# A change to a kernel

A Trainium2 kernel in raw Bass. Each change is traced through the code before it is run; then its result is given, and at the end why.

## The inputs

From the reference program:

~~~python
kernel_name = 'mk_xattn_ffn_d1_seqx_r8_4abb95'
~~~

The reference program's inputs, by name, type and shape:

~~~text
x: float32 [8, 128, 256]
ctx_2048: float32 [8, 128, 256]
L0_xattn_ssm_kernel: float32 [16, 256]
L0_xattn_D: float32 [16]
L0_ffn_router_w: float32 [16, 256]
L0_ffn_router_bias: float32 [16]
L0_ffn_expert_gate_w: float32 [16, 128, 256]
L0_ffn_expert_up_w: float32 [16, 128, 256]
L0_ffn_expert_down_w: float32 [16, 256, 128]
L0_ffn_shared_gate_w: float32 [128, 256]
L0_ffn_shared_up_w: float32 [128, 256]
L0_ffn_shared_down_w: float32 [256, 128]
~~~

## The kernel

This version passes the check below.

~~~python
from contextlib import ExitStack
import concourse.bass as bass
from concourse import mybir
from concourse.alu_op_type import AluOpType as ALU
F32 = mybir.dt.float32
F32R = mybir.dt.float32r
ACT = mybir.ActivationFunctionType
AX_X = mybir.AxisListType.X
P = 128
B = 8
L = 256
CH = L // P
HEADS = 16
HD = 8
PAIRS = HD * (HD + 1) // 2
E = 16
TOPK = 4
F = 128
WE = 6 * P
GU = 4 * P
GROUPS = [4, 4]
NG = len(GROUPS)
NBM = max(GROUPS)
B0 = [sum(GROUPS[:g]) for g in range(NG)]
STEPS = E + 1
HB = 4
BLOCKS = HEADS // HB
POOL_TERMS = 2
WARM_UP = 44
KVJ = 2
KV0 = 4
BC = HB * HD
ROWS = (STEPS - 2) // 3
LOOP_E = 3
AFTER = 2 + LOOP_E * BLOCKS
RING = 3
EPS = 1e-5
SENT = -3.0e38
TAKEN = -1.0e38
SCW = E + TOPK
PAIR_AT = [sum(HD - e for e in range(d)) for d in range(HD)]
def build(nc, kpad, dskip, d_rows, ctx_t, x_nat, x_t, w_all, router_t, bias_rows, out_t):
    with ExitStack() as ctx:
        def sb(name, shape, dt=F32):
            return ctx.enter_context(nc.sbuf_tensor(name, shape, dt))
        def sem(name):
            return ctx.enter_context(nc.semaphore(name))
        krow = sb("krow", [HEADS, P + L])
        drow = sb("drow", [HEADS, 1])
        ctxT = sb("ctxT", [P, B * CH, P])
        xnat = sb("xnat", [P, B, L])
        x1T = sb("x1T", [P, B * CH, P])
        toep = sb("toep", [P, HEADS * L])
        toep_w = sb("toep_w", [P, HB, L])
        W = NBM * CH * PAIRS
        ZW = NBM * CH * BC
        kv = sb("kv", [P, 2, HB, W])
        Y = sb("Y", [P, 2, HB, W])
        Z = sb("Z", [P, 2, HD, ZW])
        qT = sb("qT", [P, B * CH, P])
        wraw = sb("wraw", [P, STEPS * WE])
        whi = sb("whi", [P, RING, WE], F32R)
        wlo = sb("wlo", [P, RING, WE], F32R)
        hn = sb("hn", [P, NBM, L])
        NTM = NBM * P
        hhi = sb("hhi", [P, 2, CH, NTM], F32R)
        hlo = sb("hlo", [P, 2, CH, NTM], F32R)
        sg = sb("sg", [P, NTM])
        tw = sb("tw", [P, NTM])
        av = sb("av", [P, RING, NTM])
        ahi = sb("ahi", [P, RING, NTM], F32R)
        alo = sb("alo", [P, RING, NTM], F32R)
        ident = sb("ident", [P, P])
        selcol = sb("selcol", [P, E])
        sel = sb("sel", [P, P], F32R)
        rraw = sb("rraw", [P, CH * E])
        rhi = sb("rhi", [P, CH * E], F32R)
        rlo = sb("rlo", [P, CH * E], F32R)
        bias = sb("bias", [P, E])
        stats = sb("stats", [P, NBM, 6])
        mv = sb("mv", [P, 2 * B, 2])
        veps = sb("veps", [P, 2 * B])
        mhalf = sb("mhalf", [P, B])
        rstd = sb("rstd", [P, 2 * B])
        nbias = sb("nbias", [P, 2 * B])
        score = sb("score", [P, NBM, E])
        choice = sb("choice", [P, NBM, SCW])
        left = sb("left", [P, NBM, SCW])
        top = sb("top", [P, NBM, 8])
        chosen = sb("chosen", [P, NBM, E])
        wts = sb("wts", [P, NBM, E])
        tot = sb("tot", [P, NBM])
        tinv = sb("tinv", [P, NBM])
        comb = sb("comb", [P, NBM, P], F32R)
        combT = sb("combT", [P, NTM], F32R)
        act_scratch = sb("act_scratch", [P, B])
        flip = sb("flip", [P, P])
        dcol = sb("dcol", [P, HEADS])
        acc = [ctx.enter_context(nc.psum_tensor(f"acc{c}", [P, 512], F32)) for c in range(CH)]
        G = ctx.enter_context(nc.psum_tensor("G", [P, 512], F32))
        U = ctx.enter_context(nc.psum_tensor("U", [P, 512], F32))
        CB = ctx.enter_context(nc.psum_tensor("CB", [P, 512], F32))
        C = [ctx.enter_context(nc.psum_tensor(f"C{i}", [P, 512], F32)) for i in range(3)]
        cw_dram = nc.dram_tensor("combine_rows", (NG, E, NTM), F32, kind="Internal")
        toep_dram = nc.dram_tensor("toep_rows", (HEADS, P + L), F32, kind="Internal")
        s_k = sem("kernel_rows_loaded")
        s_kd = sem("kernel_rows_with_d")
        s_kout = sem("kernel_rows_stored")
        s_toep0 = sem("toeplitz_block0_loaded")
        s_toep1 = sem("toeplitz_block1_loaded")
        s_toep = sem("toeplitz_rest_loaded")
        s_ddiag = sem("d_diagonals_ready")
        s_tdiag = sem("toeplitz_block0_with_d")
        s_ctx = [sem(f"ctx_loaded{g}") for g in range(NG)]
        s_x = [sem(f"x_loaded{g}") for g in range(NG)]
        s_xT = [sem(f"xT_loaded{g}") for g in range(NG)]
        s_dcol = sem("d_loaded")
        s_router = sem("router_loaded")
        s_bias = sem("bias_loaded")
        s_w = [sem(f"weights_loaded{i}") for i in range(3)]
        s_const = sem("constants_ready")
        s_cstep = sem("constants_step")
        s_cinit = sem("combine_buffers_filled")
        s_chain = sem("vector_chain")
        s_rhi = sem("router_hi")
        s_rlo = sem("router_lo")
        s_var = sem("variances_ready")
        s_rstd = sem("rstd_ready")
        s_nb = sem("norm_bias_ready")
        s_norm = sem("rows_normalised")
        s_qn = sem("query_rows_normalised")
        s_qtp = sem("queries_transposed")
        s_q = sem("queries_ready")
        s_q1 = sem("queries_second_half_ready")
        s_kv0 = sem("kv_block0_vector_part")
        s_kv = sem("kv_ready")
        s_tw = sem("block_toeplitz_ready")
        s_conv = sem("heads_convolved")
        s_y = sem("heads_evacuated")
        s_terms = sem("terms_formed")
        s_pterms = sem("pool_terms_formed")
        s_zp = sem("pool_terms_added")
        s_sum = sem("terms_sum_step")
        s_x1 = sem("attention_added")
        s_xn = sem("x1_transposed")
        s_htp = sem("h_transposed")
        s_hh = sem("h_hi")
        s_hl = sem("h_lo")
        s_lg = sem("logits_ready")
        s_sc = sem("scores_ready")
        s_cx = sem("combine_ready")
        s_ctp = sem("combine_transposed")
        s_comb = sem("combine_in_place")
        s_wgh = sem("gate_up_hi")
        s_wgl = sem("gate_up_lo")
        s_wdh = sem("down_hi")
        s_wdl = sem("down_lo")
        s_sel = sem("select_ready")
        s_spr = sem("combine_spread")
        s_cwt = sem("combine_rows_ready")
        s_cst = sem("combine_rows_stored")
        s_cw = [sem(f"combine_row_on_all_partitions{r}") for r in range(RING)]
        s_g = sem("gate_ready")
        s_u = sem("up_ready")
        s_silu = sem("silu_ready")
        s_t = sem("weighted_silu_ready")
        s_a = sem("act_ready")
        s_ah = sem("act_hi")
        s_al = sem("act_lo")
        s_acc = sem("group_accumulated")
        s_res = sem("result_ready")
        s_out = sem("result_stored")
        kdram = toep_dram.ap()
        block = ctx.enter_context(nc.Block())
        def gsl(g):
            return slice(B0[g] * CH, (B0[g] + GROUPS[g]) * CH)
        def lncols(i):
            return (4 * i, NBM) if i < 2 else (6 + i, 1) if i < 6 else (12, NBM)
        def wcols(s, first, n):
            return wraw[:, bass.ds(s * WE + first, n)]
        def toeplitz_rows(rows, h0, h1):
            return bass.AP(rows.tensor, rows.offset + h0 * (P + L) + 1, [[1, P], [P + L, h1 - h0], [1, L]])
        toep_h = toep[:, :].rearrange("p (h l) -> p h l", h=HEADS)
        d_diag = Z[:, 1, 0:2, :].rearrange("p e (h n) -> p (e h) n", n=P)
        def conv_bank(h):
            return (C[0], C[1], C[2], CB)[h]
        def idle_bank(h):
            return (CB, U)[h % 2]
        def xn_bank(k):
            return (G, U, C[1], C[2])[k]
        def x1_row(b):
            return C[b // 2][:, (b % 2) * L:(b % 2 + 1) * L]
        CW0 = 2 * E
        cw_rows = xnat[CW0:CW0 + E, B - 2:B, :].rearrange("p b l -> p (b l)")
        def cw_all(r):
            return xnat[:, 2 * r:2 * r + 2, :].rearrange("p b l -> p (b l)")
        x1_first = x1T[:, gsl(0), :].rearrange("p (k c) n -> p k c n", c=CH)
        def result_part(t, g, c):
            return t[:, gsl(g), :].rearrange("p (a c) n -> p c a n", c=CH)[:, c]
        def query_half(g, a):
            return qT[:, gsl(g), :].rearrange("p (a c) n -> p a (c n)", a=2)[:, a, :]
        TERMS = [(d, d, 0, d) for d in range(HD)] + [(d, HD - d, d, 0) for d in range(1, HD)]
        def terms(tt, g, k, buf, first, last):
            y = Y[:, buf].rearrange("p h (c n) -> p h c n", n=PAIRS)
            q = qT[:, gsl(g), bass.ds(k * BC, BC)].rearrange("p c (h i) -> p h c i", i=HD)
            z = Z[:, buf].rearrange("p e (c h j) -> p e h c j", h=HB, j=HD)
            for d, e, qi, zj in TERMS[first:last]:
                ins = tt(z[:, e, :, :, zj:zj + HD - d], y[:, :, :, PAIR_AT[d]:PAIR_AT[d] + HD - d],
                         q[:, :, :, qi:qi + HD - d], ALU.mult)
            return ins
        @block.sync
        def _(sp):
            sp.dma_start(xnat[:, 0:NBM, :], x_nat[0:NBM].rearrange("b p l -> p b l")).then_inc(s_x[0], 16)
            sp.dma_start(ctxT[:, gsl(0), :], ctx_t[:, gsl(0), :]).then_inc(s_ctx[0], 16)
            sp.dma_start(toep_h[:, 0:HB, :], toeplitz_rows(kpad, 0, HB)).then_inc(s_toep0, 16)
            sp.dma_start(xnat[:, NBM:B, :], x_nat[NBM:B].rearrange("b p l -> p b l")).then_inc(s_x[1], 16)
            sp.wait_ge(s_kd, 1)
            sp.dma_start(kdram, krow[:, :]).then_inc(s_kout, 16)
            sp.dma_start(x1T[:, gsl(0), :], x_t[:, gsl(0), :]).then_inc(s_xT[0], 16)
            sp.wait_ge(s_kout, 16)
            sp.dma_start(toep_h[:, HB:2 * HB, :], toeplitz_rows(kdram, HB, 2 * HB)).then_inc(s_toep1, 16)
            sp.dma_start(toep_h[:, 2 * HB:HEADS, :], toeplitz_rows(kdram, 2 * HB, HEADS)).then_inc(s_toep, 16)
            for i, (a, b) in enumerate(((0, 1), (1, 3), (3, STEPS))):
                if i == 2:
                    sp.dma_start(ctxT[:, gsl(1), :], ctx_t[:, gsl(1), :]).then_inc(s_ctx[1], 16)
                sp.dma_start(wraw[:, a * WE:b * WE], w_all[:, a * WE:b * WE]).then_inc(s_w[i], 16)
            sp.dma_start(x1T[:, gsl(1), :], x_t[:, gsl(1), :]).then_inc(s_xT[1], 16)
            def combine_row(g, e, r):
                row = cw_dram.ap()[g, bass.ds(e, 1), :].to_broadcast([P, NTM])
                sp.dma_start(cw_all(r), row).then_inc(s_cw[r], 16)
            for g in range(NG):
                n0 = g * STEPS
                sp.wait_ge(s_cwt, g + 1)
                sp.dma_start(cw_dram.ap()[g], cw_rows).then_inc(s_cst, 16)
                sp.wait_ge(s_cst, 16 * (g + 1))
                for s in range(2, 2 + RING):
                    if g:
                        sp.wait_ge(s_a, n0 + s - RING + 1)
                    combine_row(g, s - 1, (n0 + s) % RING)
                if g:
                    for c in range(CH):
                        sp.wait_ge(s_res, CH * (g - 1) + c + 1)
                        sp.dma_start(result_part(out_t, g - 1, c), result_part(x1T, g - 1, c)).then_inc(s_out, 16)
                with sp.Fori(0, (STEPS - 2 - RING) // RING) as k:
                    for j in range(RING):
                        s = 2 + RING + j
                        sp.wait_ge(s_a, k * RING + (n0 + s - RING + 1))
                        combine_row(g, k * RING + (s - 1), (n0 + s) % RING)
            for c in range(CH):
                sp.wait_ge(s_res, CH * (NG - 1) + c + 1)
                sp.dma_start(result_part(out_t, NG - 1, c), result_part(x1T, NG - 1, c)).then_inc(s_out, 16)
            sp.wait_ge(s_out, 16 * CH * NG)
        @block.gpsimd
        def _(pool):
            tt = nc.gpsimd.tensor_tensor
            def rsqrt(i):
                pool.wait_ge(s_var, i + 1)
                c, n = lncols(i)
                tt(rstd[:, c:c + n], veps[:, c:c + n], mhalf[:, 0:n], ALU.pow).then_inc(s_rstd, 1)
            def kv_block(g, k, buf, first=0, last=HD):
                x = ctxT[:, gsl(g), bass.ds(k * BC, BC)].rearrange("p c (h i) -> p h c i", i=HD)
                dst = kv[:, buf, :, :].rearrange("p h (c n) -> p h c n", n=PAIRS)
                for d in range(first, last):
                    ins = tt(dst[:, :, :, PAIR_AT[d]:PAIR_AT[d] + HD - d], x[:, :, :, 0:HD - d],
                             x[:, :, :, d:HD], ALU.mult)
                if last == HD:
                    ins.then_inc(s_kv, 1)
            def pool_terms(k):
                pool.wait_ge(s_y, HB * (k + 1))
                if k >= 2:
                    pool.wait_ge(s_x1, k - 1)
                terms(tt, 0, k, k % 2, HD, HD + POOL_TERMS).then_inc(s_pterms, 1)
            def add_half(k):
                pool.wait_ge(s_terms, k + 1)
                z = Z[:, k % 2]
                tt(z[:, 0:2, :], z[:, 0:2, :], z[:, 4:6, :], ALU.add).then_inc(s_zp, 1)
            def gate_up_lo(n, r, s):
                pool.wait_ge(s_wgh, n + 1)
                tt(wlo[:, r, 0:GU], wcols(s, 0, GU), whi[:, r, 0:GU].bitcast(F32), ALU.subtract).then_inc(s_wgl, 1)
            def act_lo(g, n, r):
                pool.wait_ge(s_ah, n + 1)
                nt = GROUPS[g] * P
                tt(alo[:, r, 0:nt], av[:, r, 0:nt], ahi[:, r, 0:nt].bitcast(F32), ALU.subtract).then_inc(s_al, 1)
            nc.gpsimd.memset(mhalf[:, :], -0.5).then_inc(s_cstep, 1)
            nc.gpsimd.memset(ident[:, :], 0.0).then_inc(s_cstep, 1)
            nc.gpsimd.memset(selcol[:, :], 0.0).then_inc(s_cstep, 1)
            nc.gpsimd.memset(flip[:, :], 0.0).then_inc(s_cstep, 1)
            pool.wait_ge(s_cstep, 4)
            nc.gpsimd.affine_select(out=flip[:, :], in_=flip[:, :], compare_op=ALU.not_equal, fill=1.0,
                                    base=1 - P, pattern=[[1, P]], channel_multiplier=1).then_inc(s_const, 1)
            nc.gpsimd.affine_select(out=ident[:, :], in_=ident[:, :], compare_op=ALU.not_equal, fill=1.0,
                                    base=0, pattern=[[-1, P]], channel_multiplier=1).then_inc(s_const, 1)
            nc.gpsimd.affine_select(out=selcol[:, :], in_=selcol[:, :], compare_op=ALU.not_equal, fill=1.0,
                                    base=0, pattern=[[-1, E]], channel_multiplier=1).then_inc(s_cstep, 1)
            pool.wait_ge(s_cstep, 5)
            nc.gpsimd.affine_select(out=selcol[:, :], in_=selcol[:, :], compare_op=ALU.not_equal, fill=1.0,
                                    base=-E, pattern=[[-1, E]], channel_multiplier=1).then_inc(s_const, 1)
            pool.wait_ge(s_ctx[0], 16)
            rsqrt(0)
            kv_block(0, 0, 0, KV0)
            kv_block(0, 1, 1)
            rsqrt(1)
            for k in range(2, BLOCKS):
                pool.wait_ge(s_conv, HB * (k - 1))
                kv_block(0, k, k % 2)
                if k == 2:
                    pool_terms(1)
            add_half(1)
            rsqrt(2)
            pool.wait_ge(s_ctx[1], 16)
            pool.wait_ge(s_conv, HB * 3)
            kv_block(1, 0, 0, last=KVJ)
            pool_terms(2)
            add_half(2)
            rsqrt(3)
            kv_block(1, 0, 0, first=KVJ)
            pool_terms(3)
            gate_up_lo(0, 0, 0)
            add_half(3)
            rsqrt(4)
            rsqrt(5)
            gate_up_lo(1, 1, 1)
            for g in range(NG):
                n0 = g * STEPS
                nxt = g + 1 < NG
                gate_up_lo(n0 + 2, (n0 + 2) % RING, 2)
                act_lo(g, n0, n0 % RING)
                def lo_parts(n, n_at, s):
                    gate_up_lo(n + 2, (n_at + 2) % RING, s + 2)
                    act_lo(g, n, n_at % RING)
                def turn(k, rest, first):
                    for j in range(LOOP_E):
                        n = n0 + 2 + j
                        lo_parts(k * LOOP_E + n, n, k * LOOP_E + (2 + j))
                        if rest and j == 0:
                            kv_block(g + 1, k + 1, 0, first=KVJ)
                        if first and j == 2:
                            pool.wait_ge(s_conv, k * HB + HB * (BLOCKS + 2))
                            kv_block(g + 1, k + 2, 0, last=KVJ)
                lo_parts(n0 + 1, n0 + 1, 1)
                if nxt:
                    pool.wait_ge(s_conv, HB * (BLOCKS + 1))
                    kv_block(g + 1, 1, 0, last=KVJ)
                with pool.Fori(0, BLOCKS - 2) as k:
                    turn(k, nxt, nxt)
                turn(BLOCKS - 2, nxt, False)
                turn(BLOCKS - 1, False, False)
                for s in range(AFTER, STEPS):
                    n = n0 + s
                    if s + 2 < STEPS or nxt:
                        gate_up_lo(n + 2, (n + 2) % RING, (s + 2) % STEPS)
                    if nxt and s == 14:
                        rsqrt(6)
                    act_lo(g, n, n % RING)
        @block.scalar
        def _(act):
            def normalise(i, dst, src):
                act.wait_ge(s_nb, i + 1)
                c, n = lncols(i)
                for b in range(n):
                    ins = nc.scalar.activation(dst(b), src(b), ACT.Identity, bias=nbias[:, c + b:c + b + 1],
                                               scale=rstd[:, c + b:c + b + 1])
                ins.then_inc(s_norm, 1)
            def query_rows(g):
                act.wait_ge(s_x[g], 16)
                act.wait_ge(s_nb, g + 1)
                if g:
                    act.wait_ge(s_qtp, 2 * g)
                c, n = lncols(g)
                for b in range(n):
                    ins = nc.scalar.activation(hn[:, b, :], xnat[:, B0[g] + b, :], ACT.Identity,
                                               bias=nbias[:, c + b:c + b + 1], scale=rstd[:, c + b:c + b + 1])
                    if b % 2:
                        ins.then_inc(s_qn, 1)
            def queries(g):
                act.wait_ge(s_qtp, 2 * g + 1)
                nc.scalar.copy(query_half(g, 0), acc[0][:, :]).then_inc(s_q, 1)
            def evacuate(g, k, buf, bank, first=0, last=HB):
                for h in range(first, last):
                    act.wait_ge(s_conv, k * HB + (HB * BLOCKS * g + h + 1))
                    nc.scalar.copy(Y[:, buf, h, :], bank(h)[:, 0:W]).then_inc(s_y, 1)
            def gate_up_hi(r, s):
                nc.scalar.copy(whi[:, r, 0:GU], wcols(s, 0, GU)).then_inc(s_wgh, 1)
            def down_hi(r, s):
                nc.scalar.copy(whi[:, r, GU:WE], wcols(s, GU, WE - GU)).then_inc(s_wdh, 1)
            def silu(g, n):
                act.wait_ge(s_g, n + 1)
                nt = GROUPS[g] * P
                nc.scalar.activation(sg[:, 0:nt], G[:, 0:nt], ACT.Silu).then_inc(s_silu, 1)
            def act_hi(g, n, r):
                act.wait_ge(s_a, n + 1)
                nt = GROUPS[g] * P
                nc.scalar.copy(ahi[:, r, 0:nt], av[:, r, 0:nt]).then_inc(s_ah, 1)
            def h_hi_block(k):
                act.wait_ge(s_htp, k + 1)
                nc.scalar.copy(hhi[:, 0, :, k * P:(k + 1) * P],
                               acc[k % 2][:, 0:L].rearrange("p (c n) -> p c n", c=CH)).then_inc(s_hh, 1)
            def scores(g, bank):
                act.wait_ge(s_lg, g + 1)
                nc.scalar.activation(score[:, :, :].rearrange("p b e -> p (b e)"), bank[:, 0:NBM * E],
                                     ACT.Sigmoid).then_inc(s_sc, 1)
            def combine_in_place(g):
                act.wait_ge(s_ctp, g + 1)
                nc.scalar.copy(combT[:, :], C[2][:, :]).then_inc(s_comb, 1)
                if g:
                    act.wait_ge(s_cst, 16 * g)
                nc.scalar.copy(cw_rows, C[2][CW0:CW0 + E, :]).then_inc(s_cwt, 1)
            act.dma_start(dcol[:, :], d_rows).then_inc(s_dcol, 16)
            act.dma_start(krow[:, :], kpad).then_inc(s_k, 16)
            act.dma_start(drow[:, :], dskip).then_inc(s_k, 16)
            act.dma_start(rraw[:, :], router_t).then_inc(s_router, 16)
            act.dma_start(bias[:, :], bias_rows).then_inc(s_bias, 16)
            act.wait_ge(s_const, 1)
            nc.scalar.copy(act_scratch[:, :], mhalf[:, :])
            query_rows(0)
            act.wait_ge(s_router, 16)
            nc.scalar.copy(rhi[:, :], rraw[:, :]).then_inc(s_rhi, 1)
            queries(0)
            evacuate(0, 0, 0, conv_bank)
            query_rows(1)
            evacuate(0, 1, 1, conv_bank)
            queries(1)
            for k in range(BLOCKS):
                if k + 2 < BLOCKS:
                    act.wait_ge(s_terms, k + 1)
                    if k:
                        act.wait_ge(s_pterms, k)
                    evacuate(0, k + 2, k % 2, conv_bank)
                    normalise(2 + k, lambda b: hn[:, 0, :], lambda b, k=k: xn_bank(k)[:, 0:L])
                    h_hi_block(k)
                    if k == 1:
                        act.wait_ge(s_w[0], 16)
                        gate_up_hi(0, 0)
                        act.wait_ge(s_terms, 3)
                        act.wait_ge(s_pterms, 2)
                        evacuate(1, 0, 0, idle_bank)
                        down_hi(0, 0)
                        act.wait_ge(s_w[1], 16)
                        gate_up_hi(1, 1)
                else:
                    normalise(2 + k, lambda b: hn[:, 0, :], lambda b, k=k: xn_bank(k)[:, 0:L])
                    h_hi_block(k)
            scores(0, C[0])
            for g in range(NG):
                n0 = g * STEPS
                nxt = g + 1 < NG
                silu(g, n0)
                gate_up_hi((n0 + 2) % RING, 2)
                down_hi((n0 + 1) % RING, 1)
                act_hi(g, n0, n0 % RING)
                combine_in_place(g)
                if g == 0:
                    act.wait_ge(s_w[2], 16)
                    act.wait_ge(s_toep, 16)
                def turn(k, conv):
                    for j in range(LOOP_E):
                        n = n0 + 2 + j
                        silu(g, k * LOOP_E + n)
                        gate_up_hi((n + 2) % RING, k * LOOP_E + (4 + j))
                        down_hi((n + 1) % RING, k * LOOP_E + (3 + j))
                        if conv and j == 2:
                            act.wait_ge(s_terms, k + (BLOCKS * (g + 1) + 1))
                            evacuate(g + 1, k + 1, 0, conv_bank)
                        act_hi(g, k * LOOP_E + n, n % RING)
                        if conv and j == 0:
                            nc.scalar.copy(toep_w[:, :, :].rearrange("p h l -> p (h l)"),
                                           toep[:, bass.ds(k * HB * L + HB * L, HB * L)]).then_inc(s_tw, 1)
                silu(g, n0 + 1)
                gate_up_hi((n0 + 3) % RING, 3)
                down_hi((n0 + 2) % RING, 2)
                act_hi(g, n0 + 1, (n0 + 1) % RING)
                with act.Fori(0, BLOCKS - 1) as k:
                    turn(k, nxt)
                turn(BLOCKS - 1, False)
                for s in range(AFTER, STEPS):
                    n = n0 + s
                    silu(g, n)
                    if s + 2 < STEPS or nxt:
                        gate_up_hi((n + 2) % RING, (s + 2) % STEPS)
                    if s + 1 < STEPS or nxt:
                        down_hi((n + 1) % RING, (s + 1) % STEPS)
                    act_hi(g, n, n % RING)
                    if nxt and s == 14:
                        normalise(6, lambda b: hn[:, b, :], x1_row)
                    if nxt and s == 15:
                        act.wait_ge(s_htp, BLOCKS + 1)
                        nc.scalar.copy(hhi[:, 1, 0, :], C[2][:, :]).then_inc(s_hh, 1)
                        nc.scalar.copy(hhi[:, 1, 1, :], C[0][:, :]).then_inc(s_hh, 1)
                if nxt:
                    scores(g + 1, C[1])
        @block.vector
        def _(dve):
            tt = nc.vector.tensor_tensor
            chain = [0]
            def link(ins):
                chain[0] += 1
                ins.then_inc(s_chain, 1)
                dve.wait_ge(s_chain, chain[0])
            def statistics(i, rows):
                c, n = lncols(i)
                for b in range(n):
                    ins = nc.vector.bn_stats(stats[:, b, :], rows(b))
                link(ins)
                for b in range(n):
                    ins = nc.vector.bn_aggr(mv[:, c + b, :], stats[:, b, :])
                link(ins)
                nc.vector.tensor_scalar(veps[:, c:c + n], mv[:, c:c + n, 1], EPS, None,
                                        ALU.add).then_inc(s_var, 1)
            def norm_bias(i):
                dve.wait_ge(s_rstd, i + 1)
                c, n = lncols(i)
                nc.vector.scalar_tensor_tensor(out=nbias[:, c:c + n], in0=mv[:, c:c + n, 0], scalar=-1.0,
                                               in1=rstd[:, c:c + n], op0=ALU.mult, op1=ALU.mult).then_inc(s_nb, 1)
            def queries_half(g):
                dve.wait_ge(s_qtp, 2 * g + 2)
                nc.vector.tensor_copy(query_half(g, 1), acc[1][:, :]).then_inc(s_q1, 1)
            def add_to_x(g, k, buf):
                z = Z[:, buf, 0, :].rearrange("p (b c n) -> p b c n", c=CH, n=BC)
                if g == 0:
                    x = x1_first[:, k].rearrange("p c (b n) -> p c b n", n=BC)
                    z = z.rearrange("p b c n -> p c b n")
                else:
                    x = x1T[:, gsl(g), bass.ds(k * BC, BC)].rearrange("p (b c) n -> p b c n", c=CH)
                tt(x, x, z, ALU.add).then_inc(s_x1, 1)
            def first_terms(k):
                dve.wait_ge(s_y, HB * (k + 1))
                if k >= 2:
                    dve.wait_ge(s_x1, k - 1)
                if k == 0:
                    ins = terms(tt, 0, k, k % 2, 0, len(TERMS))
                else:
                    terms(tt, 0, k, k % 2, 0, HD)
                    ins = terms(tt, 0, k, k % 2, HD + POOL_TERMS, len(TERMS))
                ins.then_inc(s_terms, 1)
            def first_sums(k):
                z = Z[:, k % 2]
                dve.wait_ge(s_terms, k + 1)
                if k == 0:
                    link(tt(z[:, 0:4, :], z[:, 0:4, :], z[:, 4:8, :], ALU.add))
                else:
                    dve.wait_ge(s_pterms, k)
                    link(tt(z[:, 2:4, :], z[:, 2:4, :], z[:, 6:8, :], ALU.add))
                    dve.wait_ge(s_zp, k)
                tt(z[:, 0:2, :], z[:, 0:2, :], z[:, 2:4, :], ALU.add).then_inc(s_chain, 1)
                chain[0] += 1
                if k >= 1:
                    norm_bias(2 + k - 1)
                dve.wait_ge(s_chain, chain[0])
                link(tt(z[:, 0, :], z[:, 0, :], z[:, 1, :], ALU.add))
                add_to_x(0, k, k % 2)
            def next_terms(g, k, first, last):
                return terms(tt, g, k, 0, first, last)
            def next_sums(g, k):
                z = Z[:, 0]
                for i, half in enumerate((4, 2, 1)):
                    if i == 0:
                        dve.wait_ge(s_terms, k + (BLOCKS * g + 1))
                    else:
                        dve.wait_ge(s_sum, 3 * k + (3 * BLOCKS * (g - 1) + i))
                    tt(z[:, 0:half, :], z[:, 0:half, :], z[:, half:2 * half, :], ALU.add).then_inc(s_sum, 1)
                dve.wait_ge(s_sum, 3 * k + (3 * BLOCKS * (g - 1) + 3))
                add_to_x(g, k, 0)
            def down_lo(n, r, s):
                dve.wait_ge(s_wdh, n + 1)
                tt(wlo[:, r, GU:WE], wcols(s, GU, WE - GU), whi[:, r, GU:WE].bitcast(F32),
                   ALU.subtract).then_inc(s_wdl, 1)
            def activations(g, n, r, at, uses=None):
                nt = GROUPS[g] * P
                dve.wait_ge(s_silu, n + 1)
                gate = sg
                if at is not None:
                    if uses is None:
                        dve.wait_ge(s_spr, g + 1)
                        weights = CB[:, 0:nt]
                    else:
                        dve.wait_ge(s_cw[r], uses)
                        weights = cw_all(r)[:, 0:nt]
                    tt(tw[:, 0:nt], sg[:, 0:nt], weights, ALU.mult).then_inc(s_t, 1)
                    dve.wait_ge(s_t, at + 1)
                    gate = tw
                dve.wait_ge(s_u, n + 1)
                tt(av[:, r, 0:nt], gate[:, 0:nt], U[:, 0:nt], ALU.mult).then_inc(s_a, 1)
            def loaded(g, s):
                return 16 * (ROWS * g + (s - 2) // RING + 1)
            def h_lo_block(k):
                dve.wait_ge(s_hh, k + 1)
                tt(hlo[:, 0, :, k * P:(k + 1) * P], acc[k % 2][:, 0:L].rearrange("p (c n) -> p c n", c=CH),
                   hhi[:, 0, :, k * P:(k + 1) * P].bitcast(F32), ALU.subtract).then_inc(s_hl, 1)
            def combine(g):
                n = GROUPS[g]
                dve.wait_ge(s_sc, g + 1)
                dve.wait_ge(s_cinit, 2)
                link(tt(choice[:, 0:n, 0:E], score[:, 0:n, :],
                        bias[:, :].unsqueeze(1).to_broadcast([P, n, E]), ALU.add))
                for b in range(n):
                    ins = nc.vector.max(top[:, b, :], choice[:, b, 0:E])
                link(ins)
                link(nc.vector.memset(top[:, 0:n, TOPK:8], SENT))
                for b in range(n):
                    ins = nc.vector.match_replace(out=left[:, b, :], in_to_replace=top[:, b, :],
                                                  in_values=choice[:, b, :], imm_value=TAKEN)
                link(ins)
                link(tt(chosen[:, 0:n, :], choice[:, 0:n, 0:E], left[:, 0:n, 0:E], ALU.not_equal))
                link(tt(wts[:, 0:n, :], score[:, 0:n, :], chosen[:, 0:n, :], ALU.mult))
                link(nc.vector.tensor_reduce(tot[:, 0:n], wts[:, 0:n, :], AX_X, ALU.add))
                link(nc.vector.tensor_scalar(tot[:, 0:n], tot[:, 0:n], 1e-20, None, ALU.add))
                link(nc.vector.reciprocal(tinv[:, 0:n], tot[:, 0:n]))
                whole = comb[:, 0:n, CW0:CW0 + E].bitcast(F32)
                link(tt(whole, wts[:, 0:n, :], tinv[:, 0:n].unsqueeze(2).to_broadcast([P, n, E]), ALU.mult))
                link(nc.vector.tensor_copy(comb[:, 0:n, 0:E], whole))
                tt(comb[:, 0:n, E:2 * E], whole, comb[:, 0:n, 0:E].bitcast(F32),
                   ALU.subtract).then_inc(s_cx, 1)
            def result(g):
                for c in range(CH):
                    dve.wait_ge(s_acc, CH * g + c + 1)
                    if g == 0:
                        x = x1_first[:, :, c, :]
                        y = acc[c][:, :].rearrange("p (k n) -> p k n", k=BLOCKS)
                    else:
                        x = x1T[:, gsl(g), :].rearrange("p (b c) n -> p c b n", c=CH)[:, c]
                        y = acc[c][:, :].rearrange("p (b n) -> p b n", n=P)
                    tt(x, y, x, ALU.add).then_inc(s_res, 1)
            nc.vector.memset(comb[:, :, :].bitcast(F32), 0.0).then_inc(s_cinit, 1)
            nc.vector.memset(choice[:, :, :], SENT).then_inc(s_cinit, 1)
            dve.wait_ge(s_x[0], 16)
            statistics(0, lambda b: xnat[:, b, :])
            dve.wait_ge(s_dcol, 16)
            dve.wait_ge(s_const, 1)
            tt(d_diag, flip[:, :].unsqueeze(1).to_broadcast([P, HB, P]),
               dcol[:, 0:HB].unsqueeze(2).to_broadcast([P, HB, P]), ALU.mult).then_inc(s_ddiag, 1)
            dve.wait_ge(s_ctx[0], 16)
            x = ctxT[:, gsl(0), 0:BC].rearrange("p c (h i) -> p h c i", i=HD)
            dst = kv[:, 0, :, :].rearrange("p h (c n) -> p h c n", n=PAIRS)
            for d in range(KV0):
                ins = tt(dst[:, :, :, PAIR_AT[d]:PAIR_AT[d] + HD - d], x[:, :, :, 0:HD - d], x[:, :, :, d:HD], ALU.mult)
                if d == 0:
                    dve.wait_ge(s_k, 32)
                    tt(krow[:, P:P + 1], krow[:, P:P + 1], drow[:, :], ALU.add).then_inc(s_kd, 1)
                    norm_bias(0)
            ins.then_inc(s_kv0, 1)
            dve.wait_ge(s_toep0, 16)
            dve.wait_ge(s_ddiag, 1)
            tt(toep_h[:, 0:HB, 0:P], toep_h[:, 0:HB, 0:P], d_diag, ALU.add).then_inc(s_tdiag, 1)
            dve.wait_ge(s_x[1], 16)
            statistics(1, lambda b: xnat[:, NBM + b, :])
            dve.wait_ge(s_rhi, 1)
            tt(rlo[:, :], rraw[:, :], rhi[:, :].bitcast(F32), ALU.subtract).then_inc(s_rlo, 1)
            queries_half(0)
            norm_bias(1)
            dve.wait_ge(s_q1, 1)
            dve.wait_ge(s_q, 1)
            dve.wait_ge(s_xT[0], 16)
            for k in range(BLOCKS + 1):
                if k < BLOCKS:
                    first_terms(k)
                if k >= 1:
                    dve.wait_ge(s_xn, k)
                    statistics(2 + k - 1, lambda b, k=k: xn_bank(k - 1)[:, 0:L])
                if 2 <= k:
                    h_lo_block(k - 2)
                if k == 1:
                    queries_half(1)
                if k < BLOCKS:
                    first_sums(k)
                else:
                    norm_bias(2 + k - 1)
            dve.wait_ge(s_w[0], 16)
            down_lo(0, 0, 0)
            h_lo_block(BLOCKS - 1)
            dve.wait_ge(s_bias, 16)
            dve.wait_ge(s_const, 3)
            nc.vector.tensor_copy(sel[:, :], selcol[:, 0:1].to_broadcast([P, P])).then_inc(s_sel, 1)
            combine(0)
            for g in range(NG):
                n0 = g * STEPS
                nxt = g + 1 < NG
                activations(g, n0, n0 % RING, None)
                down_lo(n0 + 1, (n0 + 1) % RING, 1)
                if g:
                    result(g - 1)
                if nxt:
                    dve.wait_ge(s_q, g + 2)
                    dve.wait_ge(s_q1, g + 2)
                    dve.wait_ge(s_xT[g + 1], 16)
                activations(g, n0 + 1, (n0 + 1) % RING, g * E)
                down_lo(n0 + 2, (n0 + 2) % RING, 2)
                def turn(k):
                    for j in range(LOOP_E):
                        n = n0 + 2 + j
                        activations(g, k * LOOP_E + n, n % RING, k * LOOP_E + (g * E + 1 + j), k * 16 + loaded(g, 2 + j))
                        down_lo(k * LOOP_E + (n + 1), (n + 1) % RING, k * LOOP_E + (3 + j))
                        if nxt and j == 0:
                            dve.wait_ge(s_y, k * HB + (HB * BLOCKS * (g + 1) + HB))
                            dve.wait_ge(s_x1, k + BLOCKS * (g + 1))
                            next_terms(g + 1, k, 0, 7)
                        if nxt and j == 1:
                            next_terms(g + 1, k, 7, len(TERMS)).then_inc(s_terms, 1)
                            next_sums(g + 1, k)
                with dve.Fori(0, BLOCKS) as k:
                    turn(k)
                for s in range(AFTER, STEPS):
                    n = n0 + s
                    if nxt and s == 14:
                        dve.wait_ge(s_xn, BLOCKS + 1)
                        statistics(6, x1_row)
                    activations(g, n, n % RING, g * E + s - 1, loaded(g, s))
                    if s + 1 < STEPS or nxt:
                        down_lo(n + 1, (n + 1) % RING, (s + 1) % STEPS)
                    if nxt and s == 14:
                        norm_bias(6)
                    if nxt and s == 15:
                        for c, src in enumerate((C[2], C[0])):
                            dve.wait_ge(s_hh, BLOCKS + c + 1)
                            ins = tt(hlo[:, 1, c, :], src[:, :], hhi[:, 1, c, :].bitcast(F32), ALU.subtract)
                        ins.then_inc(s_hl, 1)
                if nxt:
                    combine(g + 1)
            result(NG - 1)
        @block.tensor
        def _(pe):
            mm = nc.tensor.matmul
            def queries(g, a):
                pe.wait_ge(s_qn, 2 * g + a + 1)
                if g:
                    pe.wait_ge((s_q, s_q1)[a], g)
                for b in (2 * a, 2 * a + 1):
                    for c in range(CH):
                        at = (b % 2) * L + c * P
                        ins = nc.tensor.transpose(acc[a][:, at:at + P], hn[:, b, c * P:(c + 1) * P], ident[:, :])
                ins.then_inc(s_qtp, 1)
            def convolve(g, h, buf, out, matrices):
                m = kv[:, buf, h, :].rearrange("p (b c n) -> p b c n", c=CH, n=PAIRS)
                y = out[:, 0:W].rearrange("p (b c n) -> p b c n", c=CH, n=PAIRS)
                near, far = matrices[:, 0:P], matrices[:, P:L]
                mm(y[:, :, 0, :], near, m[:, :, 0, :], start=True, stop=True)
                mm(y[:, :, 1, :], near, m[:, :, 1, :], start=True, stop=False)
                mm(y[:, :, 1, :], far, m[:, :, 0, :], start=False, stop=True).then_inc(s_conv, 1)
            def convolve_first(k, first=0, last=HB):
                pe.wait_ge(s_kv, k + 1)
                for h in range(first, last):
                    if k:
                        pe.wait_ge(s_y, HB * (k - 1) + h + 1)
                    convolve(0, h, k % 2, conv_bank(h), toep_h[:, HB * k + h, :])
            def x1_rows_block(k):
                pe.wait_ge(s_x1, k + 1)
                for c in range(CH):
                    ins = nc.tensor.transpose(xn_bank(k)[:, c * P:(c + 1) * P], x1_first[:, k, c, :], ident[:, :])
                ins.then_inc(s_xn, 1)
            def h_block(k):
                pe.wait_ge(s_norm, k + 1)
                if k == 0:
                    pe.wait_ge(s_q, NG)
                    pe.wait_ge(s_q1, NG)
                if k >= 2:
                    pe.wait_ge(s_hl, k - 1)
                for c in range(CH):
                    ins = nc.tensor.transpose(acc[k % 2][:, c * P:(c + 1) * P], hn[:, 0, c * P:(c + 1) * P],
                                              ident[:, :])
                ins.then_inc(s_htp, 1)
            def product3(out, whi_, wlo_, xhi, xlo, start, stop):
                mm(out, whi_, xhi, start=start, stop=False, skip_group_check=True)
                mm(out, whi_, xlo, start=False, stop=False, skip_group_check=True)
                return mm(out, wlo_, xhi, start=False, stop=stop, skip_group_check=True)
            def router(g, b, bank):
                out = bank[:, b * E:(b + 1) * E]
                for c in range(CH):
                    h1, h2 = (t[:, g % 2, c, b * P:(b + 1) * P] for t in (hhi, hlo))
                    r1, r2 = (t[:, c * E:(c + 1) * E] for t in (rhi, rlo))
                    mm(out, h1, r1, start=(c == 0), stop=False)
                    mm(out, h1, r2, start=False, stop=False)
                    ins = mm(out, h2, r1, start=False, stop=(c == CH - 1))
                return ins
            def combine_turned(g):
                pe.wait_ge(s_cx, g + 1)
                for b in range(GROUPS[g]):
                    ins = nc.tensor.transpose(C[2][:, b * P:(b + 1) * P], comb[:, b, :].bitcast(F32), ident[:, :])
                ins.then_inc(s_ctp, 1)
            def spread(g):
                pe.wait_ge(s_comb, g + 1)
                pe.wait_ge(s_sel, 1)
                if g:
                    pe.wait_ge(s_t, (g - 1) * E + 1)
                mm(CB[:, 0:GROUPS[g] * P], sel[:, :], combT[:, 0:GROUPS[g] * P], start=True,
                   stop=True).then_inc(s_spr, 1)
            def hidden(g, r, half, out, t=slice(0, NTM)):
                for c in range(CH):
                    at = (2 * half + c) * P
                    ins = product3(out[:, t], whi[:, r, at:at + P], wlo[:, r, at:at + P],
                                   hhi[:, g % 2, c, t], hlo[:, g % 2, c, t], c == 0, c == CH - 1)
                return ins
            def gate(g, n, r):
                pe.wait_ge(s_wgl, n + 1)
                hidden(g, r, 0, G).then_inc(s_g, 1)
            def up(g, r):
                hidden(g, r, 1, U).then_inc(s_u, 1)
            def down(g, n, r, first=False, last=False):
                nt = GROUPS[g] * P
                pe.wait_ge(s_ah, n + 1)
                pe.wait_ge(s_wdl, n + 1)
                chunk = [slice(GU + c * P, GU + (c + 1) * P) for c in range(CH)]
                for c in range(CH):
                    mm(acc[c][:, 0:nt], whi[:, r, chunk[c]], ahi[:, r, 0:nt], start=first, stop=False,
                       skip_group_check=True)
                    mm(acc[c][:, 0:nt], wlo[:, r, chunk[c]], ahi[:, r, 0:nt], start=False, stop=False,
                       skip_group_check=True)
                pe.wait_ge(s_al, n + 1)
                for c in range(CH):
                    ins = mm(acc[c][:, 0:nt], whi[:, r, chunk[c]], alo[:, r, 0:nt], start=False, stop=last,
                             skip_group_check=True)
                    if last:
                        ins.then_inc(s_acc, 1)
            pe.wait_ge(s_const, 3)
            for i in range(WARM_UP):
                nc.tensor.transpose(acc[1][:, 0:P], ident[:, :], ident[:, :])
            queries(0, 0)
            pe.wait_ge(s_kv0, 1)
            pe.wait_ge(s_tdiag, 1)
            convolve_first(0, 0, 2)
            queries(0, 1)
            convolve_first(0, 2)
            pe.wait_ge(s_toep1, 16)
            convolve_first(1)
            queries(1, 0)
            queries(1, 1)
            x1_rows_block(0)
            pe.wait_ge(s_toep, 16)
            convolve_first(2)
            x1_rows_block(1)
            h_block(0)
            convolve_first(3)
            h_block(1)
            pe.wait_ge(s_y, HB * BLOCKS)
            x1_rows_block(2)
            pe.wait_ge(s_rlo, 1)
            router(0, 0, C[0])
            pe.wait_ge(s_kv, BLOCKS + 1)
            pe.wait_ge(s_norm, 2)
            for h in range(HB):
                if h >= 2:
                    pe.wait_ge(s_y, HB * BLOCKS + h - 1)
                convolve(1, h, 0, idle_bank(h), toep_h[:, h, :])
            half_a, half_b = slice(0, NTM // 2), slice(NTM // 2, NTM)
            pe.wait_ge(s_wgl, 1)
            pe.wait_ge(s_hl, 2)
            hidden(0, 0, 0, G, half_a)
            h_block(2)
            x1_rows_block(3)
            router(0, 1, C[0])
            pe.wait_ge(s_y, HB * BLOCKS + HB)
            hidden(0, 0, 1, U, half_a)
            h_block(3)
            pe.wait_ge(s_hl, 3)
            router(0, 2, C[0])
            pe.wait_ge(s_hl, 4)
            router(0, 3, C[0]).then_inc(s_lg, 1)
            hidden(0, 0, 0, G, half_b).then_inc(s_g, 1)
            hidden(0, 0, 1, U, half_b).then_inc(s_u, 1)
            for g in range(NG):
                n0 = g * STEPS
                nxt = g + 1 < NG
                if g:
                    pe.wait_ge(s_silu, n0)
                    gate(g, n0, n0 % RING)
                    pe.wait_ge(s_a, n0)
                    up(g, n0 % RING)
                    down(g - 1, n0 - 1, (n0 - 1) % RING, last=True)
                pe.wait_ge(s_silu, n0 + 1)
                gate(g, n0 + 1, (n0 + 1) % RING)
                combine_turned(g)
                pe.wait_ge(s_a, n0 + 1)
                up(g, (n0 + 1) % RING)
                spread(g)
                if g:
                    pe.wait_ge(s_res, CH * g)
                down(g, n0, n0 % RING, first=True)
                def turn(k, conv):
                    for j in range(LOOP_E):
                        n = n0 + 2 + j
                        pe.wait_ge(s_silu, k * LOOP_E + n)
                        gate(g, k * LOOP_E + n, n % RING)
                        if conv and j == 2:
                            pe.wait_ge(s_kv, k + (BLOCKS * (g + 1) + 2))
                            pe.wait_ge(s_tw, k + 1)
                            for h in range(HB):
                                convolve(g + 1, h, 0, conv_bank(h), toep_w[:, h, :])
                        pe.wait_ge(s_a, k * LOOP_E + n)
                        up(g, n % RING)
                        down(g, k * LOOP_E + (n - 1), (n - 1) % RING)
                with pe.Fori(0, BLOCKS - 1) as k:
                    turn(k, nxt)
                turn(BLOCKS - 1, False)
                for s in range(AFTER, STEPS):
                    n = n0 + s
                    pe.wait_ge(s_silu, n)
                    gate(g, n, n % RING)
                    if nxt and s == 14:
                        pe.wait_ge(s_x1, BLOCKS * (g + 2))
                        for b in range(NBM):
                            for c in range(CH):
                                ins = nc.tensor.transpose(x1_row(b)[:, c * P:(c + 1) * P],
                                                          x1T[:, (B0[1] + b) * CH + c, :], ident[:, :])
                        ins.then_inc(s_xn, 1)
                    pe.wait_ge(s_a, n)
                    up(g, n % RING)
                    down(g, n - 1, (n - 1) % RING)
                    if nxt and s == 15:
                        pe.wait_ge(s_norm, BLOCKS + 1)
                        for c, dst in enumerate((C[2], C[0])):
                            for b in range(NBM):
                                ins = nc.tensor.transpose(dst[:, b * P:(b + 1) * P], hn[:, b, c * P:(c + 1) * P],
                                                          ident[:, :])
                        ins.then_inc(s_htp, 1)
                if nxt:
                    pe.wait_ge(s_hl, BLOCKS + 1)
                    for b in range(NBM):
                        ins = router(g + 1, b, C[1])
                    ins.then_inc(s_lg, 1)
            down(NG - 1, NG * STEPS - 1, (NG * STEPS - 1) % RING, last=True)
def kernel(x, ctx_2048, L0_xattn_ssm_kernel, L0_xattn_D, L0_ffn_router_w, L0_ffn_router_bias,
           L0_ffn_expert_gate_w, L0_ffn_expert_up_w, L0_ffn_expert_down_w, L0_ffn_shared_gate_w,
           L0_ffn_shared_up_w, L0_ffn_shared_down_w):
    import numpy as np
    import concourse.bacc as bacc
    from concourse.bass_utils import run_bass_kernel_spmd
    def positions_first(a):
        return np.ascontiguousarray(np.asarray(a).reshape(B, P, CH, P).transpose(3, 0, 2, 1).reshape(P, B * CH, P))
    def tokens_first(a):
        a = np.asarray(a)
        first = a[:NBM].reshape(NBM, BLOCKS, BC, CH, P).transpose(4, 1, 3, 0, 2).reshape(P, NBM * CH, P)
        second = a[NBM:].reshape(NBM, P, CH, P).transpose(3, 0, 2, 1).reshape(P, NBM * CH, P)
        return np.ascontiguousarray(np.concatenate([first, second], 1))
    def with_shared(shared, experts):
        return np.concatenate([np.asarray(shared)[None], np.asarray(experts)], 0)
    def in_first(w):
        return w.reshape(STEPS, F, CH, P).transpose(3, 0, 2, 1).reshape(P, STEPS, CH * F)
    xs = np.asarray(x)
    gate = in_first(with_shared(L0_ffn_shared_gate_w, L0_ffn_expert_gate_w))
    up = in_first(with_shared(L0_ffn_shared_up_w, L0_ffn_expert_up_w))
    down = with_shared(L0_ffn_shared_down_w, L0_ffn_expert_down_w).transpose(2, 0, 1)
    ker = np.asarray(L0_xattn_ssm_kernel)
    arrays = {
        "kernel_rows": np.ascontiguousarray(np.concatenate([np.zeros((HEADS, P), ker.dtype), ker], 1)),
        "d_skip": np.ascontiguousarray(np.asarray(L0_xattn_D).reshape(HEADS, 1)),
        "d_rows": np.ascontiguousarray(np.broadcast_to(np.asarray(L0_xattn_D), (P, HEADS))),
        "ctx_t": np.ascontiguousarray(positions_first(ctx_2048)[::-1]),
        "x_nat": np.ascontiguousarray(xs),
        "x_t": tokens_first(xs),
        "w_all": np.ascontiguousarray(np.concatenate([gate, up, down], 2).reshape(P, STEPS * WE)),
        "router_t": np.ascontiguousarray(
            np.asarray(L0_ffn_router_w).reshape(E, CH, P).transpose(2, 1, 0).reshape(P, CH * E)),
        "bias_rows": np.ascontiguousarray(np.broadcast_to(np.asarray(L0_ffn_router_bias), (P, E))),
    }
    nc = bacc.Bacc("TRN2", target_bir_lowering=False, num_devices=1)
    args = [nc.dram_tensor(name, a.shape, mybir.dt.from_np(a.dtype), kind="ExternalInput").ap()
            for name, a in arrays.items()]
    out = nc.dram_tensor("out_t", (P, B * CH, P), F32, kind="ExternalOutput").ap()
    build(nc, *args, out)
    r = run_bass_kernel_spmd(nc, [arrays], core_ids=[0])
    got = r.results[0]["out_t"]
    first = got[:, :NBM * CH].reshape(P, BLOCKS, CH, NBM, BC).transpose(3, 1, 4, 2, 0).reshape(NBM, P, L)
    second = got[:, NBM * CH:].reshape(P, NBM, CH, P).transpose(1, 3, 2, 0).reshape(NBM, P, L)
    return np.ascontiguousarray(np.concatenate([first, second], 0))
~~~

## The check

Each version is built for the chip and then run in the instruction-level simulator with its race detector on. The run must end, and the outputs must be finite and agree with the reference within bounds. A version can fail by a data race, a semaphore race, a deadlock, NaN or inf, wrong values, a read of memory that it has not written, or a refusal by the build. The simulator fills memory that was never written with NaN and refuses most reads of bytes that still belong to an earlier tile.

## Change 1, to the kernel above

~~~diff
--- before.py
+++ after.py
@@ -351,7 +351,8 @@
                         gate_up_lo(n + 2, (n + 2) % RING, (s + 2) % STEPS)
                     if nxt and s == 14:
                         rsqrt(6)
-                    act_lo(g, n, n % RING)
+                    if s + 1 < STEPS or nxt:
+                        act_lo(g, n, n % RING)
         @block.scalar
         def _(act):
             def normalise(i, dst, src):
@@ -715,10 +716,16 @@
                         ins.then_inc(s_hl, 1)
                 if nxt:
                     combine(g + 1)
+            n = NG * STEPS - 1
+            dve.wait_ge(s_ah, n + 1)
+            tt(alo[:, n % RING, :], av[:, n % RING, :], ahi[:, n % RING, :].bitcast(F32), ALU.subtract).then_inc(s_al, 1)
             result(NG - 1)
         @block.tensor
         def _(pe):
             mm = nc.tensor.matmul
+            def keep_busy(n, bank):
+                for i in range(n):
+                    nc.tensor.transpose(bank[:, 0:P], ident[:, :], ident[:, :])
             def queries(g, a):
                 pe.wait_ge(s_qn, 2 * g + a + 1)
                 if g:
@@ -810,8 +817,7 @@
                     if last:
                         ins.then_inc(s_acc, 1)
             pe.wait_ge(s_const, 3)
-            for i in range(WARM_UP):
-                nc.tensor.transpose(acc[1][:, 0:P], ident[:, :], ident[:, :])
+            keep_busy(WARM_UP, acc[1])
             queries(0, 0)
             pe.wait_ge(s_kv0, 1)
             pe.wait_ge(s_tdiag, 1)
@@ -843,14 +849,18 @@
             pe.wait_ge(s_wgl, 1)
             pe.wait_ge(s_hl, 2)
             hidden(0, 0, 0, G, half_a)
+            pe.wait_ge(s_y, HB * BLOCKS + HB - 1)
+            keep_busy(10, CB)
             h_block(2)
             x1_rows_block(3)
             router(0, 1, C[0])
             pe.wait_ge(s_y, HB * BLOCKS + HB)
             hidden(0, 0, 1, U, half_a)
+            keep_busy(9, CB)
             h_block(3)
             pe.wait_ge(s_hl, 3)
             router(0, 2, C[0])
+            keep_busy(5, CB)
             pe.wait_ge(s_hl, 4)
             router(0, 3, C[0]).then_inc(s_lg, 1)
             hidden(0, 0, 0, G, half_b).then_inc(s_g, 1)
~~~

### Trace

1. The hunks in order.
 - Pool tail loop: `act_lo` is guarded by `if s + 1 < STEPS or nxt`. One `alo` write and one `s_al` increment vanish, for g=1, s=16, n=33.
 - DVE, before `result(NG - 1)`: a wait `s_ah >= 34`, then a subtract of `av` and `ahi` into `alo` slot 33 % 3 = 0, with an `s_al` increment.
 - PE: new helper `keep_busy(n, bank)`, transposes of `ident` into columns 0:128 of a bank.
 - PE warm-up: the loop becomes `keep_busy(WARM_UP, acc[1])`.
 - PE middle: a wait `s_y >= 19`, then 10 transposes into `CB`, and further on 9 and 5 more.

2. Warm-up. The helper issues the same 44 transposes into `acc[1][:, 0:P]` after `s_const >= 3`. The stream is identical.

3. Who uses `CB` around the first 10? `idle_bank(h)` is `(CB, U)[h % 2]`, so group-1 convolutions h=0 and h=2 write `CB`, h=1 and h=3 write `U`. ACT `evacuate(1, 0, 0, idle_bank)` reads them in order and raises `s_y` to 17, 18, 19, 20. The h=2 read of `CB` makes 19, and the new wait is `HB * BLOCKS + HB - 1` = 19. All of `s_y` comes from ACT, a strict FIFO with completion-attached increments. The read of `CB` therefore ends before the first filler transpose. This also keeps the two engines off one bank at once, which the Trainium skill's PSUM page makes an error.

4. Can that wait close a cycle? To reach 19, ACT needs `s_terms >= 3`, `s_pterms >= 2`, and convolution h=2 of group 1, which PE issued earlier. `s_terms` = 3 is `first_terms(2)` on DVE, needing `s_y` 12 and `s_x1` 1. `s_pterms` = 2 is `pool_terms(2)`, which also precedes anything needing later PE work. Besides, the next `h_block(2)` waits `s_norm >= 3`, and `normalise(4)` stands after this evacuation in ACT's order. The old code already waited for 20 by that path; no new cycle.

5. The 9 and 5 later transposes: does anybody read `CB` between? The next reader is DVE `activations` with `weights = CB[:, 0:nt]`, behind `s_spr >= 1`. That comes from `spread(0)`, a later matmul on the same PE over columns 0:512 with `start=True`. MATMULs complete in program order, so the fillers land first and the spread overwrites all of them. `conv_bank(3)` is also `CB`, but its group-0 reads ended at `s_y` 16 and its group-1 use comes much later.

6. Do the fillers break an open accumulation? `router(0, b, C[0])` and `hidden` write `C[0]`, `G`, `U`. A transpose into `CB` touches only `CB`'s bits. `ident` is fp32, finished before `s_const >= 3`, and never rewritten. Both operands and the output are the same kind as in the warm-up.

7. Legality of the moved subtraction. DVE reads SBUF fp32 `av`, fp32 view of `ahi`, and writes F32R `alo`, as `down_lo` does for `wlo`. The width is `NTM` = 512 and `GROUPS[1] * P` is 512. Start partitions are all 0. No space changes.

8. Data ordering of the moved subtraction. `ahi` slot 0 for n=33 is written by ACT `act_hi`, whose increment makes `s_ah` 34. ACT had waited `s_a >= 34`, so `av` is complete too. Old readers of `alo` slot 0 are in `down(30)`. PE issues those before `up(33)`, and DVE's `activations(33)` waited `s_u >= 34`, so they ended. The Pool write of slot 0 for n=30 was seen by `down(30)` through `s_al >= 31`. These bytes are ordered.

9. Counting `s_al`. Before: Pool alone, increment n+1 from `act_lo(n)`, n = 0..33. Now Pool gives 33 (n = 0..32) and DVE one. The final `down(1, 33, 0, last=True)` waits for 34, which needs every increment. The total is right, so there is no hang, and that last wait is unambiguous.

10. Which earlier wait might be met by DVE's increment? PE at s=16 runs `gate(33)`, `wait_ge(s_a, 33)`, `up(33)`, then `down(g, 32, 2)`. The latter holds `pe.wait_ge(s_al, n + 1)` = 33. It is meant to be met by Pool's `act_lo(32)`. Is DVE's increment held back until after that wait?
 - DVE needs `s_ah >= 34`: ACT `act_hi(33)`, which needs `s_a >= 34`.
 - That is `activations(33)`, needing `s_silu >= 34` (after `gate(33)`), `s_cw`, its own `s_t`, and `s_u >= 34` (after `up(33)`).
 `up(33)` precedes the `s_al >= 33` wait in PE's stream. The chain never passes that wait.

11. Is DVE's increment instead ordered after Pool's `act_lo(32)`? The last PE wait on `s_al` before `up(33)` is in `down(31)`: 32, covering Pool's n=31 only. `gate(33)` waits `s_wgl >= 34`, and Pool issues `gate_up_lo(33)` at s=14 (n+2 = 31+2), before `act_lo(31)`. At s=15 no `gate_up_lo` is issued, since s+2 = 17 and `nxt` is false, so `act_lo(32)` has no later Pool signal but its own `s_al`. ACT's `silu`, `act_hi` and SP's combine-row loads wait on nothing from Pool for n=32. No edge is found.

12. Consequence. With `s_al` at 32 and Pool still on `act_lo(32)`, DVE may bring it to 33. PE would pass the wait in `down(32)` and read `alo` slot 2 while Pool writes it. In usual timing Pool starts at `s_ah` 33, a whole expert step ahead of DVE, so the values would come out right. Yet the ordering is missing: two increments on different engines can each satisfy the wait for 33. Elsewhere engines sharing a job have separate semaphores (`s_q`/`s_q1`, `s_terms`/`s_pterms`, `s_kv0`/`s_kv`), and `s_k`, raised by two DMAs, is waited on only at its total of 32.

13. Weighing. The fillers in `CB` are closed by `s_y >= 19` and by PE order before `spread(0)`. Values, build and progress look sound. The remaining fault is `s_al`: unordered Pool and DVE increments against PE's wait for 33. An ordering-based race detector should report it as a semaphore race whatever the actual timing. Only a detector that judges by observed times would let it go. The forecast is a semaphore race at `down(32)`.

Verdict before the run: it fails with a semaphore race (chance of passing: 13 in 100).

### Result

The version failed with a semaphore race.

~~~text
SemaphoreRace: DVE (I-1526) increments semaphore 170:act_lo from 33 to 34 and is not ordered after PE (I-2408)'s wait for it >= 33, which can be met by Pool (I-536) (incremented it to 33) and also by this update: on hardware the wait may pass after either.
~~~

## Trying a fix

Steps 10 to 12 found this fault. Semaphore 170 is `s_al`; Pool's `act_lo` for n=32 makes it 33, DVE's new subtract makes it 34, and PE's wait for 33 stands in `down(32)`. DVE needs an edge from Pool's increment; `dve.wait_ge(s_al, n)` supplies it.

~~~diff
--- before.py
+++ after.py
@@ -719,4 +719,5 @@
             n = NG * STEPS - 1
             dve.wait_ge(s_ah, n + 1)
+            dve.wait_ge(s_al, n)
             tt(alo[:, n % RING, :], av[:, n % RING, :], ahi[:, n % RING, :].bitcast(F32), ALU.subtract).then_inc(s_al, 1)
             result(NG - 1)
~~~

With n = 33, DVE waits for all 33 Pool increments, so its own follows every increment that PE's wait for 33 counts, which makes it safe. The final count stays 34. Pool's last `act_lo` needs only `s_ah` 33 and earlier Pool work, so no cycle forms. The remaining risk is a hidden fault around the `CB` fillers, but `s_y` 19 and PE order cover them. Chance of passing: 94 in 100.

The patched version passed the check.

The patched version passed, which confirms that the added wait cures the fault in the simulator; it was not run on a chip. It gives up DVE's freedom to form the last `alo` while Pool is still on `act_lo` for n = 32. A separate semaphore for DVE, with the final `down` waiting on it, would avoid that order. The `CB` fillers passed only together with the rest.

## Why change 1 failed

For a wait for at least a count, another engine's increment is safe if it is ordered after the wait, or after the increments that the wait counted. This rule belongs to the counting wait, and the message reports the missing order. In the kernel before the change Pool alone raised `s_al`, once per step n.

A chip could give a wrong result: the message says "on hardware the wait may pass after either", and the code had no other edge protecting `alo` slot 2.

The trace in hindsight. The trace's forecast was right. Steps 10 and 11 decided it, and both hold. Step 9's total of 34 also holds, but a right total does not order the increments that make it.

Step 12's "In usual timing Pool starts at `s_ah` 33, a whole expert step ahead of DVE" is an untimed guess. The patched version keeps the `CB` fillers and the moved subtract, so its pass bears out steps 3 to 8 in the simulator only.

To carry over. When one instruction of a counted series moves to another engine but keeps the series' semaphore, check each earlier wait on it: the new increment must be ordered after that wait or after the increments that the wait counts. A correct total does not show this.
